# A change to a kernel

A Trainium2 kernel in raw Bass for eight cores. Each change is traced through the code before it is run; then its result is given, and at the end why.

## The inputs

From the reference program:

~~~python
kernel_name = 'mk_macaron_d1_jaxref_r8_aea259'
_drawn_inputs = setup_inputs
def setup_inputs(seed: int=0):
    np.random.seed(seed)
    _w = jnp.asarray
    def _L0_attn_setup():
        import jax, jax.numpy as jnp
        import numpy as np
        NUM_HEADS = 16
        key = jax.random.key(seed)
        ks = jax.random.split(key, 11)
        B, S, D = (4, 128, 128)
        M = 128
        hd = D // NUM_HEADS
        s = 0.02
        return {'x': jax.random.normal(ks[0], (B, S, D), jnp.float32), 'Wq': jax.random.normal(ks[1], (D, D), jnp.float32) * s, 'bq': jax.random.normal(ks[2], (D,), jnp.float32) * s, 'Wk': jax.random.normal(ks[3], (D, D), jnp.float32) * s, 'bk': jax.random.normal(ks[4], (D,), jnp.float32) * s, 'Wv': jax.random.normal(ks[5], (D, D), jnp.float32) * s, 'bv': jax.random.normal(ks[6], (D,), jnp.float32) * s, 'Wo': jax.random.normal(ks[7], (D, D), jnp.float32) * s, 'bo': jax.random.normal(ks[8], (D,), jnp.float32) * s, 'rel_k': jax.random.normal(ks[9], (2 * M + 1, hd), jnp.float32), 'rel_v': jax.random.normal(ks[10], (2 * M + 1, hd), jnp.float32)}
    _L0_attn_in = _L0_attn_setup()
    def _L0_ffn_setup():
        import jax, jax.numpy as jnp
        import numpy as np
        HIDDEN = 128
        INTER = 512
        key = jax.random.key(seed)
        k1, k2, k3, k4, k5 = jax.random.split(key, 5)
        hidden_states = jax.random.normal(k1, (4, 256, HIDDEN), dtype=jnp.float32)
        W1 = jax.random.normal(k2, (HIDDEN, INTER), dtype=jnp.float32) * (1.0 / np.sqrt(HIDDEN))
        b1 = jax.random.normal(k3, (INTER,), dtype=jnp.float32) * 0.02
        W2 = jax.random.normal(k4, (INTER, HIDDEN), dtype=jnp.float32) * (1.0 / np.sqrt(INTER))
        b2 = jax.random.normal(k5, (HIDDEN,), dtype=jnp.float32) * 0.02
        return {'hidden_states': hidden_states, 'W1': W1, 'b1': b1, 'W2': W2, 'b2': b2}
    _L0_ffn_in = _L0_ffn_setup()
    _d = {'L0_attn_x': _L0_attn_in['x'], 'L0_attn_Wq': _L0_attn_in['Wq'], 'L0_attn_bq': _L0_attn_in['bq'], 'L0_attn_Wk': _L0_attn_in['Wk'], 'L0_attn_bk': _L0_attn_in['bk'], 'L0_attn_Wv': _L0_attn_in['Wv'], 'L0_attn_bv': _L0_attn_in['bv'], 'L0_attn_Wo': _L0_attn_in['Wo'], 'L0_attn_bo': _L0_attn_in['bo'], 'L0_attn_rel_k': _L0_attn_in['rel_k'], 'L0_attn_rel_v': _L0_attn_in['rel_v'], 'L0_ffn_W1': _L0_ffn_in['W1'], 'L0_ffn_b1': _L0_ffn_in['b1'], 'L0_ffn_W2': _L0_ffn_in['W2'], 'L0_ffn_b2': _L0_ffn_in['b2']}
    _x0 = _d['L0_attn_x']
    _d['L0_attn_x'] = jax.random.normal(jax.random.fold_in(jax.random.key(seed), 1), (8, 512, 128), dtype=_x0.dtype)
    del _x0
    return _d
def setup_inputs(seed=0):
    import zlib
    import numpy as np
    out = dict(_drawn_inputs(seed))
    spreads = {}
    factors = {'L0_attn_Wq': 6.465,
     'L0_attn_bq': 8.0,
     'L0_attn_Wk': 8.0,
     'L0_attn_bk': 8.0,
     'L0_attn_Wv': 7.096,
     'L0_attn_bv': 8.0,
     'L0_attn_bo': 3.181,
     'L0_attn_rel_k': 5.117,
     'L0_ffn_b1': 5.104,
     'L0_ffn_b2': 3.433}
    for name, (base, spread) in spreads.items():
        noise = np.random.default_rng([zlib.crc32(name.encode()), seed]).standard_normal(out[name].shape)
        drawn = base * np.exp(spread * noise) if base else spread * noise
        out[name] = jnp.asarray(drawn.astype(out[name].dtype))
    for name, factor in factors.items():
        out[name] = (out[name] * factor).astype(out[name].dtype)
    return out
~~~

## The kernel

This version passes the check below. Parts that the changes do not touch are left out, as marked.

~~~python
from contextlib import ExitStack
import numpy as np
import concourse.bass as bass
from concourse import mybir
F32 = mybir.dt.float32
BF16 = mybir.dt.bfloat16
ALU = mybir.AluOpType
ACT = mybir.ActivationFunctionType
AX = mybir.AxisListType.X
CORES = 8
P = 128
S, D = 512, 128
H, HD = 16, 8
INTER = 512
REL = 128
NC = S // P
UQ = 32
UPG = P // UQ
UNITS = S // UQ
COLS = H * UQ
HALF_S = S // 2
EPS = 1e-5
SCALE = float(HD) ** -0.5
PAIRS = [(0, 0), (0, 1), (0, 2), (1, 0), (1, 1), (1, 2), (2, 0), (2, 1)]
PARTS = 3
NP = len(PAIRS)
Q_ROWS = [slice(0, 3), slice(3, 6), slice(6, 8)]
HALF = NP * HD
TR0, TRW = 512, 1024
NEARW = 2 * REL + 1
TV0 = 2 * P - 1
TVW = 3 * P
QUAD = 4
TILES = P // (QUAD * HD)
ROWQ = QUAD * TILES
SUM_ROW = 3 * HD
W_BUFS = 3
WARM_NORM, WARM_SPLIT, WARM_END = 3, 3, 2
def seat(h):
    return (h // 3, h % 3, 0) if h < 12 else (h - 12, 0, 1)
BY_QUADRANT = sorted(range(H), key=lambda h: (seat(h)[2], seat(h)[1], seat(h)[0]))
def small_constants():
    p = np.arange(P)
    ident = np.eye(P, dtype=np.float32)
# ... lines 45 to 67 left out
CW = small_constants().shape[1]
C_PART, C_OWN = P, P + PARTS
C_GATHER = C_OWN + 2 * QUAD
C_SEL = C_GATHER + 2 * (P + H)
SEL_K, SEL_R, SEL_N = 0, 6, 18
def build(nc, x, wqT, wkT, wvT, woT, bq, bk, bv, bo, relk_rows, relv_ext, w1, b1, w2, b2, cst, stk, out):
    with ExitStack() as ctx:
        def sb(name, shape, dt=F32):
            return ctx.enter_context(nc.sbuf_tensor(name, shape, dt))
        def ps(name, shape):
            return ctx.enter_context(nc.psum_tensor(name, shape, F32))
        def sem(name):
            return ctx.enter_context(nc.semaphore(name))
        stack_q = nc.dram_tensor("stack_q", (3, H, HD, NP, S), BF16).ap()
        w1_sb = sb("w1_sb", [P, INTER])
        w2_sb = sb("w2_sb", [P, NC, D])
        wq_sb, wk_sb, wv_sb, wo_sb = (sb(n, [P, D]) for n in ("wq_sb", "wk_sb", "wv_sb", "wo_sb"))
# ... lines 85 to 90 left out
        ident = cst_sb[:, 0:P]
# ... lines 92 to 100 left out
        x1 = sb("x1", [P, NC, D])
        xn3 = sb("xn3", [P, D])
        st4, mv4, rstd4 = sb("st4", [P, NC, 6]), sb("mv4", [P, NC, 2]), sb("rstd4", [P, NC])
# ... lines 104 to 116 left out
        mx = [sb(f"mx{i}", [P, COLS]) for i in range(2)]
        top = [sb(f"top{i}", [P, UPG]) for i in range(2)]
        mb = [sb(f"mb{i}", [P, COLS]) for i in range(2)]
        rown = sb("rown", [P, H, HALF])
        o_sb = sb("o_sb", [P, 2, P])
        rden, att, attT = sb("rden", [P, H]), sb("att", [P, P]), sb("attT", [P, P])
        xn4 = [w[0][:, 0, NC * i:NC * i + NC, :] for i in range(2)]
        xnT = [w[0][:, 1, 0:NC, :].rearrange("p m t -> p (m t)"), xn2T[:]]
        hT = w[0][:, 3].rearrange("p (i m) t -> p i (m t)", m=NC)
        def room(buf, sizes):
            flat, at = w[buf][:].rearrange("p c h q -> p (c h q)"), np.cumsum([0] + sizes)
            return [flat[:, int(a):int(z)] for a, z in zip(at, at[1:])]
        x_in, xb, relk_f, relk_rest, relk_mix, relk_part, kp, k_rest = room(
            1, [S, S, NEARW, NEARW, NEARW, NEARW, PARTS * S // 2, S])
        x_in, xb = (t.rearrange("p (c d) -> p c d", c=NC) for t in (x_in, xb))
# ... lines 132 to 135 left out
        ps_s = ps("ps_s", [P, NC * COLS])
        ps_x = ps("ps_x", [P, 4 * 512])
        ps_m = ps_x[:, 0:512]
        ps_r = ps_x[:, 512:1024]
        def ps_o(G):
            return ps_x[:, 1024:1536] if G < NC - 1 else ps_s[:, 3 * COLS:4 * COLS]
        def post(G, i, n=P):
            if G == NC - 1:
                bank = (ps_s[:, 2 * COLS:3 * COLS], ps_s[:, 0:COLS], ps_s[:, COLS:2 * COLS], ps_m)[i]
                return bank[:, 0:n]
            return ps_x[:, 1536 + P * i:1536 + P * i + n]
        x_loaded, cst_loaded, up_loaded, down_loaded = sem("x_loaded"), sem("cst_loaded"), sem("up_loaded"), sem("down_loaded")
        qkv_loaded, stk_loaded, relk_loaded = sem("qkv_loaded"), sem("stk_loaded"), sem("relk_loaded")
        late_loaded, tv_loaded = sem("late_loaded"), sem("tv_loaded")
        zeros_set, halves_set, zeroed, qeo_zeroed = sem("zeros_set"), sem("halves_set"), sem("zeroed"), sem("qeo_zeroed")
        ones_set, seats_set = sem("ones_set"), sem("seats_set")
        stats, var_made, rstds, xn_made = sem("stats"), sem("var_made"), sem("rstds"), sem("xn_made")
        transposed, xnT_made = sem("transposed"), sem("xnT_made")
        up_done, relu_done, down_done = sem("up_done"), sem("relu_done"), sem("down_done")
        half_made, xb_made, x1_made, x1_biased = sem("half_made"), sem("xb_made"), sem("x1_made"), sem("x1_biased")
        q_done, k_done, later_q_done, v_done = sem("q_done"), sem("k_done"), sem("later_q_done"), sem("v_done")
        k_part, q_part = [[sem(f"{n}_part{i}") for i in range(PARTS)] for n in "kq"]
        k_left, q_left, later_q, later_q_left = sem("k_left"), sem("q_left"), sem("later_q"), sem("later_q_left")
        q_low, even_odd = sem("q_low"), [sem("even_odd1"), sem("even_odd2")]
        tr_step = sem("tr_step")
# ... lines 161 to 180 left out
        x_t = x.rearrange("(t p) d -> p t d", p=P)
# ... lines 182 to 189 left out
        N_LATE = len(late_loads) + NC
        def at_least(e, s, n):
            if n > 0:
                e.wait_ge(s, n)
        def lay_values(n):
            src, dst = ps_o(0).rearrange("p (c h d) -> p c h d", c=NC, d=HD), (v_pad, v_far)[n]
            for place in range(4):
                lo, hi, step = (place, 12, 3) if place < 3 else (12, H, 1)
                c0 = HD * (place % 3)
                yield dst[:, :, lo:hi:step, c0:c0 + HD], src[:, :, lo:hi:step, :]
        LAST_HALVES = [slice(NC // 2, NC), slice(0, NC // 2)]
        CHUNK_HALVES = [((0, 1), (2, 3))] * (NC - 1) + [((2, 3), (0, 1))]
        LATER = [slice(P, 2 * P), slice(2 * P, S)]
        N_STORED = 16 * 3 * PARTS
# ... lines 204 to 211 left out
        K_SHARE = [4, 6]
        def cast_keys(copy, share, hf):
            pairs = (slice(0, K_SHARE[hf]), slice(K_SHARE[hf], H // 2))[share]
            bank = (ps_s, ps_x)[hf].rearrange("p (a s) -> p a s", s=HALF_S)
            return copy(k2[:, pairs, HALF_S * hf:HALF_S * (hf + 1)], bank[:, pairs])
        def load_queries(sp, g, pause=False):
            q = slice(P * g, P * g + P)
            for hp in range(2):
                rows = slice(HALF * hp, HALF * hp + HALF)
                if pause and hp:
                    sp.wait_ge(scored, NC * (UPG * (g - 1) + 1) + 2)
                sp.dma_start(qh[rows, g % 2].rearrange("r (a hp) q -> r hp a q", hp=2)[:, hp],
                             stack_q[0].rearrange("(a hp) d c s -> hp (d c) a s", hp=2)[hp][:, :, q]
                             ).then_inc(q_ready[g], 16)
                if pause:
                    sp.wait_ge(scored, NC * (UPG * (g - 1) + hp) + NC)
                sp.dma_start(qq[rows, g % 2], stack_q[1 + hp].rearrange("h d c s -> (d c) h s")[:, :, q]
                             ).then_inc(q_ready[g], 16)
        block = ctx.enter_context(nc.Block())
        @block.sync
        def _(sp):
            sp.dma_start(x_in, x_t).then_inc(x_loaded, 16)
            for loads, loaded in ((cst_loads, cst_loaded), (up_loads, up_loaded), (relk_loads, relk_loaded), (down_loads, down_loaded),
                                  ([(stk_f, stk)], stk_loaded), (qkv_loads, qkv_loaded), (tv_loads, tv_loaded), (late_loads, late_loaded)):
                for dst, src in loads:
                    sp.dma_start(dst, src).then_inc(loaded, 16)
            for c in range(NC):
                sp.dma_start(relv_far[:, c, :],
                             bass.AP(relv_ext.tensor, c // 2 * 2 * TV0 * HD, [[0, P], [1, HD]])).then_inc(late_loaded, 16)
            for n, cols in enumerate(LATER):
                for i, pairs in enumerate(Q_ROWS):
                    sp.wait_ge(even_odd[n], 2 * (i + 1))
                    for k, src in enumerate((qp, qe, qo)):
                        sp.dma_start(stack_q[k].rearrange("h d c s -> (h d) c s")[:, pairs, cols],
                                     src[:, i:i + 1, cols].to_broadcast([P, len(range(NP)[pairs]), cols.stop - cols.start])
                                     ).then_inc(q_stored, 16)
                if n == 0:
                    sp.wait_ge(q_stored, N_STORED)
                    load_queries(sp, 1)
            sp.wait_ge(q_stored, 2 * N_STORED)
            for g in range(2, NC):
                sp.wait_ge(scored, NC * UPG * (g - 1))
                load_queries(sp, g, pause=g == NC - 1)
            for G in range(NC):
                sp.wait_ge(fin_made, G + 1)
                sp.dma_start(out_t[G], out_sb[G][:]).then_inc(out_stored, 16)
            sp.wait_ge(out_stored, 16 * NC)
        @block.tensor
        def _(pe):
            def transpose_half(i, hf):
                for m in (2 * hf, 2 * hf + 1):
                    pe.wait_ge(xn_made, NC * i + m + 1)
                    bank = ps_s[:, HALF_S * hf:HALF_S * hf + HALF_S] if i else ps_x[:, 512 * hf:512 * hf + HALF_S]
                    mm = pe.transpose(bank[:, P * (m % 2):P * (m % 2) + P], xn4[i][:, m, :], ident)
                mm.then_inc(transposed, 1)
            def warm(n, bank):
                for _ in range(n):
                    pe.matmul(bank, zeros[:, 0:P], zeros[:], start=True, stop=True)
            def stack_queries(i):
                pe.wait_ge(q_part[i], 1)
                for beta in range(4):
                    for b in range(4):
                        mm = pe.matmul(ps_x[:, 512 * b + P * beta:512 * b + P * beta + P],
                                       stk_bf[32 * b:32 * b + 32, SEL_R + PARTS * beta + i, :], qp[32 * b:32 * b + 32, i, 0:P],
                                       start=(i == 0 and beta == 0), stop=(i == PARTS - 1 and beta == 3), skip_group_check=True)
                if i == PARTS - 1:
                    mm.then_inc(q_stacked, 1)
            def stack_keys(hf):
                for i in range(PARTS):
                    pe.wait_ge(k_part[i], hf + 1)
                    for al in range(2):
                        for b in range(4):
                            mm = pe.matmul((ps_s, ps_x)[hf][:, 512 * b + HALF_S * al:512 * b + HALF_S * (al + 1)],
                                           stk_bf[32 * b:32 * b + 32, SEL_K + PARTS * al + i, :],
                                           kp[32 * b:32 * b + 32, i, HALF_S * hf:HALF_S * (hf + 1)],
                                           start=(i == 0 and al == 0), stop=(i == PARTS - 1 and al == 1), skip_group_check=True)
                mm.then_inc(k_stacked, 1)
            def project_later_queries():
                pe.matmul(ps_r[:, 0:HALF_S], wq_sb[:], xnT[1][:, HALF_S:S], start=True, stop=True).then_inc(later_q_done, 1)
            def project_value_bias():
                pe.wait_ge(late_loaded, 16 * N_LATE)
                pe.matmul(ps_s[:, S:S + P], bv_sb[:].to_broadcast([P, P]), wo_sb[:],
                          start=True, stop=True).then_inc(bias_row_done, 1)
            def project_values():
                for c in range(NC):
                    mm = pe.matmul(ps_o(0)[:, P * c:P * c + P], xnT[1][:, P * c:P * c + P], wv_sb[:], start=True, stop=True)
                mm.then_inc(v_done, 1)
# ... lines 299 to 322 left out
            def turn(u):
                pe.wait_ge(maxed, u + 1)
                at_least(pe, max_copied, u)
                for b in range(UPG):
                    mm = pe.transpose(ps_m[:, P * b:P * b + P], mx[u % 2][:, P * b:P * b + P], ident)
                mm.then_inc(max_turned, 1)
            def spread_max(u):
                pe.wait_ge(top_made, u + 1)
                for b in range(UPG):
                    mm = pe.transpose(ps_m[:, P * b:P * b + P], top[u % 2][:, b:b + 1].to_broadcast([P, P]), ident)
                mm.then_inc(max_known, 1)
# ... lines 334 to 391 left out
            def turn_attention(G):
                pe.wait_ge(att_made, G + 1)
                pe.transpose(post(G, 2), att[:], ident).then_inc(att_turned, 1)
            def project(G):
                pe.wait_ge(attT_made, G + 1)
                pe.matmul(post(G, 0), attT[:], wo_sb[:], start=True, stop=True).then_inc(projected, 1)
            def transpose_x2(G):
                pe.wait_ge(xn3_made, G + 1)
                pe.transpose(post(G, 0), xn3[:], ident).then_inc(x2_transposed, 1)
            def up(G):
                pe.wait_ge(xn3T_made, G + 1)
                for i in range(NC):
                    mm = pe.matmul(post(G, i), w1_sb[:, P * i:P * i + P], xn3T[:], start=True, stop=True)
                    if i == NC - 1 or G == NC - 1:
                        mm.then_inc(x2_up_done, 1)
# ... lines 407 to 410 left out
                    if G == NC - 1:
                        pe.wait_ge((h3_made, h3_last)[i % 2], (G + 1, 1)[i % 2] + i // 2)
                    mm = pe.matmul(post(G, 0), h3T[G % 2][:, i, :], w2_sb[:, i, :], start=(i == 0), stop=(i == NC - 1))
                mm.then_inc(x2_down_done, 1)
            pe.wait_ge(zeros_set, 1)
            def first_up(hf, half):
                for i in (2 * half, 2 * half + 1):
                    mm = pe.matmul(ps_s[:, HALF_S * (NC * hf + i):HALF_S * (NC * hf + i + 1)], w1_sb[:, P * i:P * i + P],
                                   xnT[0][:, HALF_S * hf:HALF_S * (hf + 1)], start=True, stop=True)
                mm.then_inc(up_done, 1)
            def first_down(hf):
                pe.wait_ge(relu_done, hf + 1)
                for m in (2 * hf, 2 * hf + 1):
                    for i in range(NC):
                        mm = pe.matmul(ps_x[:, 512 * (2 + hf) + P * (m % 2):512 * (2 + hf) + P * (m % 2) + P],
                                       hT[:, i, P * m:P * m + P], w2_sb[:, i, :], start=(i == 0), stop=(i == NC - 1))
                mm.then_inc(down_done, 1)
            def project_keys(hf):
                pe.matmul(ps_s[:, S * (2 + hf):S * (2 + hf) + HALF_S], wk_sb[:],
                          xnT[1][:, HALF_S * hf:HALF_S * (hf + 1)], start=True, stop=True).then_inc(k_done, 1)
            pe.wait_ge(cst_loaded, 16)
            transpose_half(0, 0)
            pe.wait_ge(up_loaded, 16 * len(up_loads))
            pe.wait_ge(xnT_made, 1)
            first_up(0, 0)
            transpose_half(0, 1)
            first_up(0, 1)
            pe.wait_ge(xnT_made, 2)
            first_up(1, 0)
            pe.wait_ge(down_loaded, 16 * len(down_loads))
            first_down(0)
            first_up(1, 1)
            first_down(1)
            pe.wait_ge(qkv_loaded, 16 * len(qkv_loads))
            transpose_half(1, 0)
            pe.wait_ge(xnT_made, 3)
            pe.matmul(ps_s[:, S:S + HALF_S], wq_sb[:], xnT[1][:, 0:HALF_S], start=True, stop=True).then_inc(q_done, 1)
            project_keys(0)
            pe.wait_ge(stk_loaded, 16)
            pe.wait_ge(x1_made, 2)
            stack_queries(0)
            warm(WARM_NORM, ps_s[:, 3 * S:4 * S])
            stack_queries(1)
            transpose_half(1, 1)
            stack_queries(2)
            pe.wait_ge(xnT_made, 4)
            project_keys(1)
            pe.wait_ge(q_left, 1)
            project_value_bias()
            warm(WARM_SPLIT, ps_s[:, 0:S])
            pe.wait_ge(k_left, 2)
            pe.wait_ge(bias_row_made, 1)
            stack_keys(0)
            pe.wait_ge(q_cast_act, 2)
            pe.wait_ge(q_cast_dve, 2)
            stack_keys(1)
            pe.wait_ge(tr_step, TR_STEPS)
            pe.wait_ge(k_cast_act, 1)
            pe.wait_ge(k_cast_dve, 1)
# ... lines 470 to 589 left out
            down(2)
            down(3)
        @block.scalar
        def _(act):
            def copy_half(i, hf):
                act.wait_ge(transposed, 2 * i + hf + 1)
                bank = ps_s[:, HALF_S * hf:HALF_S * hf + HALF_S] if i else ps_x[:, 512 * hf:512 * hf + HALF_S]
                act.copy(xnT[i][:, HALF_S * hf:HALF_S * (hf + 1)], bank).then_inc(xnT_made, 1)
            def evacuate(t, pair):
                g, j = divmod(t, UPG)
                if j == 0 and pair == 0:
                    at_least(act, w_read, g - W_BUFS + 1)
                    if g == 2:
                        act.wait_ge(q_stored, 2 * N_STORED)
                act.wait_ge(scored, NC * t + 2 * pair + 2)
                dst = w[g % W_BUFS][:, 2 * pair:2 * pair + 2, :, UQ * j:UQ * j + UQ].rearrange("p c h q -> p (c h) q")
                src = ps_s[:, 2 * COLS * pair:2 * COLS * (pair + 1)].rearrange("p (a q) -> p a q", q=UQ)
                act.copy(dst, src).then_inc(evacuated, 1)
            def exponent(u, chunks=slice(0, NC)):
                g, j = divmod(u, UPG)
                second = int(chunks == LAST_HALVES[1])
# ... lines 611 to 613 left out
            def copy_max(u):
                act.wait_ge(max_known, u + 1)
                at_least(act, shifted, u - 1)
                act.copy(mb[u % 2][:], ps_m).then_inc(max_copied, 1)
            def copy_o(G):
                act.wait_ge(o_done, G + 1)
                at_least(act, compacted, G)
                act.copy(o_sb[:].rearrange("p r q -> p (r q)"), ps_o(G)[:, 0:2 * P]).then_inc(o_copied, 1)
            def copy_attention(G):
                act.wait_ge(att_turned, G + 1)
                at_least(act, projected, G)
                act.copy(attT[:], post(G, 2)).then_inc(attT_made, 1)
            def copy_x2(G):
                act.wait_ge(x2_transposed, G + 1)
                act.copy(xn3T[:], post(G, 0)).then_inc(xn3T_made, 1)
            def relu(G):
                act.wait_ge(x2_up_done, G + 1)
                for i in range(NC):
                    ins = act.activation(h3T[G % 2][:, i, :], post(G, i), ACT.Relu, bias=b1_sb[:, i:i + 1])
                ins.then_inc(h3_made, 1)
            def relu_last():
                for i in (0, 2):
                    act.wait_ge(x2_up_done, NC + i)
                    act.activation(h3T[(NC - 1) % 2][:, i, :], post(NC - 1, i), ACT.Relu,
                                   bias=b1_sb[:, i:i + 1]).then_inc(h3_made, 1)
            def first_relu(hf, half):
                act.wait_ge(up_done, 2 * hf + half + 1)
                for i in (2 * half, 2 * half + 1):
                    ins = act.activation(hT[:, i, HALF_S * hf:HALF_S * (hf + 1)],
                                         ps_s[:, HALF_S * (NC * hf + i):HALF_S * (NC * hf + i + 1)], ACT.Relu,
                                         bias=b1_sb[:, i:i + 1])
                if half == 1:
                    ins.then_inc(relu_done, 1)
            def table_edges(n):
                rows, a, z = slice(HALF * n, HALF * n + HALF), TR0 - REL + n, TR0 + REL + n
                act.copy(tr[rows, 0:a], tr[rows, a:a + 1].to_broadcast([HALF, a])).then_inc(tr_step, 1)
                act.copy(tr[rows, z + 1:TRW], tr[rows, z:z + 1].to_broadcast([HALF, TRW - z - 1])).then_inc(tr_step, 1)
            copy_half(0, 0)
            first_relu(0, 0)
            copy_half(0, 1)
            first_relu(0, 1)
            first_relu(1, 0)
            act.wait_ge(tr_step, 8)
            table_edges(0)
            first_relu(1, 1)
            table_edges(1)
            def upper_queries():
                act.wait_ge(q_done, 1)
                act.activation(qp[:, 0, 0:HALF_S], ps_s[:, S:S + HALF_S], ACT.Identity, bias=bq_sb[:, 0:1]).then_inc(q_part[0], 1)
            def middle_queries():
                act.wait_ge(q_left, 1)
                act.copy(qp[:, 1, 0:HALF_S], q_rest[:, 0:HALF_S]).then_inc(q_part[1], 1)
            def upper_keys(hf):
                act.wait_ge(k_done, hf + 1)
                act.activation(kp[:, 0, HALF_S * hf:HALF_S * (hf + 1)], ps_s[:, S * (2 + hf):S * (2 + hf) + HALF_S],
                               ACT.Identity, bias=bk_sb[:, 0:1]).then_inc(k_part[0], 1)
            def middle_keys(hf):
                cols = slice(HALF_S * hf, HALF_S * (hf + 1))
                act.wait_ge(k_left, hf + 1)
                act.copy(kp[:, 1, cols], k_rest[:, cols]).then_inc(k_part[1], 1)
            def query_cast(of_heads):
                act.wait_ge(q_stacked, 1)
                cast_queries(act.copy, 0, of_heads).then_inc(q_cast_act, 1)
            def key_cast(hf):
                act.wait_ge(k_stacked, hf + 1)
                cast_keys(act.copy, 0, hf).then_inc(k_cast_act, 1)
            def later_queries():
                act.wait_ge(later_q_done, 1)
                act.activation(q_rest[:, HALF_S:S], ps_r[:, 0:HALF_S], ACT.Identity, bias=bq_sb[:, 0:1]).then_inc(later_q, 1)
                act.wait_ge(later_q, 1)
                act.copy(qp[:, 0, HALF_S:S], q_rest[:, HALF_S:S]).then_inc(q_part[0], 1)
            def near_values():
                act.wait_ge(seats_set, 1)
                act.wait_ge(v_done, 1)
                for dst, src in lay_values(0):
                    act.copy(dst, src).then_inc(v_laid[0], 1)
            def later_middle():
                act.wait_ge(later_q_left, 1)
                act.copy(qp[:, 1, HALF_S:S], q_rest[:, HALF_S:S]).then_inc(q_part[1], 1)
            act.wait_ge(qkv_loaded, 16 * len(qkv_loads))
            copy_half(1, 0)
            upper_queries()
            upper_keys(0)
            middle_queries()
            copy_half(1, 1)
            middle_keys(0)
            act.wait_ge(zeroed, ZEROED)
            query_cast(True)
            upper_keys(1)
            act.wait_ge(bias_row_done, 1)
            act.copy(bias_row[:], ps_s[:, S:S + P]).then_inc(bias_row_made, 1)
            query_cast(False)
            middle_keys(1)
            key_cast(0)
            key_cast(1)
            evacuate(0, 0)
            evacuate(0, 1)
            evacuate(1, 0)
            later_queries()
# ... lines 713 to 788 left out
            copy_x2(2)
            relu(2)
            copy_x2(3)
            relu_last()
        @block.vector
        def _(dve):
            def moments(i, src, chunks):
                lo, hi = chunks[0], chunks[-1] + 1
                n0 = 2 * NC * i + 2 * lo
                for m in chunks:
                    dve.bn_stats(st4[:, m, :], src[:, m, :]).then_inc(stats, 1)
                for k, m in enumerate(chunks):
                    dve.wait_ge(stats, n0 + k + 1)
                    dve.bn_aggr(mv4[:, m, :], st4[:, m, :]).then_inc(stats, 1)
                dve.wait_ge(stats, n0 + 2 * len(chunks))
                dve.tensor_scalar(var4[:, lo:hi], mv4[:, lo:hi, 1], EPS, None, ALU.add).then_inc(var_made, 1)
            def normalise(i, src, chunks):
                dve.wait_ge(rstds, 2 * i + chunks[0] // 2 + 1)
                for m in chunks:
                    dve.tensor_scalar(xn4[i][:, m, :], src[:, m, :], mv4[:, m, 0:1], rstd4[:, m:m + 1],
                                      ALU.subtract, ALU.mult).then_inc(xn_made, 1)
            def first_residual(hf):
                dve.wait_ge(down_done, hf + 1)
                dve.wait_ge(xb_made, 1)
                dve.scalar_tensor_tensor(out=x1[:, 2 * hf:2 * hf + 2, :],
                                         in0=ps_x[:, 512 * (2 + hf):512 * (2 + hf) + HALF_S].rearrange("p (m d) -> p m d", m=2),
                                         scalar=0.5, in1=xb[:, 2 * hf:2 * hf + 2, :],
                                         op0=ALU.mult, op1=ALU.add).then_inc(x1_made, 1)
            def left_queries():
                dve.wait_ge(q_part[0], 1)
                dve.scalar_tensor_tensor(out=q_rest[:, 0:HALF_S], in0=ps_s[:, S:S + HALF_S], scalar=bq_sb[:, 0:1],
                                         in1=qp[:, 0, 0:HALF_S], op0=ALU.add, op1=ALU.subtract).then_inc(q_left, 1)
            def left_keys(hf):
                cols = slice(HALF_S * hf, HALF_S * (hf + 1))
                dve.wait_ge(k_part[0], hf + 1)
                dve.scalar_tensor_tensor(out=k_rest[:, cols], in0=ps_s[:, S * (2 + hf):S * (2 + hf) + HALF_S],
                                         scalar=bk_sb[:, 0:1], in1=kp[:, 0, cols],
                                         op0=ALU.add, op1=ALU.subtract).then_inc(k_left, 1)
            def lower_queries():
                dve.wait_ge(q_part[1], 1)
                dve.tensor_tensor(qp[:, 2, 0:P], q_rest[:, 0:P], qp[:, 1, 0:P], ALU.subtract).then_inc(q_part[2], 1)
            def lower_keys():
                dve.wait_ge(k_part[1], 1)
                dve.tensor_tensor(kp[:, 2, 0:HALF_S], k_rest[:, 0:HALF_S], kp[:, 1, 0:HALF_S], ALU.subtract).then_inc(k_part[2], 1)
            def query_cast(of_heads):
                dve.wait_ge(q_stacked, 1)
                cast_queries(dve.tensor_copy, 1, of_heads).then_inc(q_cast_dve, 1)
            def key_cast(hf):
                dve.wait_ge(k_stacked, hf + 1)
                cast_keys(dve.tensor_copy, 1, hf).then_inc(k_cast_dve, 1)
# ... lines 839 to 867 left out
            def unit_max(t):
                dve.wait_ge(mtmp_made, t + 2)
                at_least(dve, max_turned, t - 1)
                dve.tensor_tensor(mx[t % 2][:], mtmp[:, 0].rearrange("p h q -> p (h q)"),
                                  mtmp[:, 1].rearrange("p h q -> p (h q)"), ALU.max).then_inc(maxed, 1)
            def top_of(u):
                dve.wait_ge(max_turned, u + 1)
                at_least(dve, max_known, u - 1)
                dve.reduce_max(top[u % 2][:], ps_m.rearrange("p (b k) -> p b k", b=UPG), axis=AX).then_inc(top_made, 1)
# ... lines 877 to 883 left out
            def invert_sums(G):
                dve.wait_ge(compacted, G + 1)
                at_least(dve, att_made, G)
                dve.reciprocal(rden[:], post(G, 0, P + H)[:, P:P + H]).then_inc(rden_made, 1)
# ... lines 888 to 893 left out
            def second_residual(G):
                dve.wait_ge(projected, G + 1)
                dve.wait_ge(x1_biased, 1)
                dve.tensor_tensor(x2[G][:], post(G, 0), x1[:, G, :], ALU.add).then_inc(x2_made, 1)
            def second_moments(G):
# ... lines 899 to 902 left out
                dve.wait_ge(x2_stats, 2 * G + 2)
                dve.tensor_scalar(var[:], mv[:, 1:2], EPS, None, ALU.add).then_inc(x2_var, 1)
            def second_norm(G):
                dve.wait_ge(x2_rstd, G + 1)
                at_least(dve, x2_transposed, G)
                dve.tensor_scalar(xn3[:], x2[G][:], mv[:, 0:1], rstd[:, 0:1],
                                  ALU.subtract, ALU.mult).then_inc(xn3_made, 1)
            def finish(G):
                dve.wait_ge(x2_down_done, G + 1)
                dve.wait_ge(x2_biased, G + 1)
                dve.scalar_tensor_tensor(out=out_sb[G][:], in0=post(G, 0), scalar=0.5, in1=x2[G][:],
                                         op0=ALU.mult, op1=ALU.add).then_inc(fin_made, 1)
            dve.memset(zeros[:], 0.0).then_inc(zeros_set, 1)
            dve.memset(qh[:, 0].rearrange("p h q -> p (h q)").bitcast(F32), 0.0).then_inc(zeroed, 1)
            dve.memset(qq[:, 0].rearrange("p h q -> p (h q)").bitcast(F32), 0.0).then_inc(zeroed, 1)
            dve.wait_ge(x_loaded, 16)
            halves = [range(0, 2), range(2, 4)]
            for half in halves:
                moments(0, x_in, half)
            for half in halves:
                normalise(0, x_in, half)
            dve.wait_ge(cst_loaded, 16)
            dve.wait_ge(relk_loaded, 16)
            dve.tensor_copy(relk_part, relk_f).then_inc(tr_step, 1)
            dve.wait_ge(tr_step, 1)
            dve.tensor_tensor(relk_rest, relk_f, relk_part, ALU.subtract).then_inc(tr_step, 1)
            dve.tensor_scalar(relk_mix, relk_part, part[:, 0:1], None, ALU.mult).then_inc(tr_step, 1)
            dve.wait_ge(tr_step, 3)
            dve.tensor_copy(relk_part, relk_rest).then_inc(tr_step, 1)
            dve.wait_ge(tr_step, 4)
            dve.tensor_tensor(relk_rest, relk_rest, relk_part, ALU.subtract).then_inc(tr_step, 1)
            dve.scalar_tensor_tensor(out=relk_mix, in0=relk_part, scalar=part[:, 1:2], in1=relk_mix,
                                     op0=ALU.mult, op1=ALU.add).then_inc(tr_step, 1)
            dve.wait_ge(tr_step, 6)
            for n in range(2):
                rows, j0 = slice(HALF * n, HALF * n + HALF), TR0 - REL + n
                dve.scalar_tensor_tensor(out=tr[rows, j0:j0 + NEARW], in0=relk_rest[rows], scalar=part[rows, 2:3],
                                         in1=relk_mix[rows], op0=ALU.mult, op1=ALU.add).then_inc(tr_step, 1)
            first_residual(0)
            dve.wait_ge(x1_made, 1)
            moments(1, x1, halves[0])
            normalise(1, x1, halves[0])
            first_residual(1)
            dve.wait_ge(x1_made, 2)
            moments(1, x1, halves[1])
            dve.wait_ge(qkv_loaded, 16 * len(qkv_loads))
            left_queries()
            normalise(1, x1, halves[1])
            lower_queries()
            left_keys(0)
            query_cast(True)
            lower_keys()
            left_keys(1)
            query_cast(False)
            key_cast(0)
            key_cast(1)
            def bias_x1():
                dve.wait_ge(bias_summed, 1)
                dve.tensor_tensor(x1[:], x1[:], bo_sb[:].unsqueeze(1).to_broadcast([P, NC, D]), ALU.add).then_inc(x1_biased, 1)
            def relu_rest():
                for i in (1, 3):
                    dve.wait_ge(x2_up_done, NC + i)
                    dve.tensor_scalar(h3T[(NC - 1) % 2][:, i, :], post(NC - 1, i), b1_sb[:, i:i + 1], 0.0, ALU.add,
                                      ALU.max).then_inc(h3_last, 1)
# ... lines 967 to 1063 left out
        def _(pool):
            def root(norm, lo, hi):
                pool.wait_ge(var_made, norm)
                pool.tensor_tensor(rstd4[:, lo:hi], var4[:, lo:hi], minus_half[:, lo:hi], ALU.pow).then_inc(rstds, 1)
            def later_block(n):
                cols = LATER[n]
                for i in range(PARTS):
                    pool.wait_ge(q_part[i] if i < 2 else q_low, n + 1)
                    for k, dst in enumerate((qe, qo)):
                        pool.tensor_copy(dst[:, i, cols].rearrange("p (s two) -> p s two", two=2)[:, :, k],
                                         qp[:, i, cols].rearrange("p (s two) -> p s two", two=2)[:, :, k]
                                         ).then_inc(even_odd[n], 1)
                    if i == 1:
                        pool.tensor_tensor(qp[:, 2, cols], q_rest[:, cols], qp[:, 1, cols], ALU.subtract).then_inc(q_low, 1)
            pool.memset(minus_half[:], -0.5).then_inc(halves_set, 1)
            pool.memset(v_pad[:], 0.0).then_inc(ones_set, 1)
            pool.memset(v_far[:], 0.0).then_inc(ones_set, 1)
            pool.wait_ge(halves_set, 1)
            for hf in range(2):
                root(1 + hf, 2 * hf, 2 * hf + 2)
            pool.wait_ge(xn_made, NC)
            pool.memset(qh[:, 1].rearrange("p h q -> p (h q)").bitcast(F32), 0.0).then_inc(zeroed, 1)
            pool.wait_ge(down_loaded, 16 * len(down_loads))
            pool.tensor_scalar(b2_half[:], b2_sb[:], 0.5, None, ALU.mult).then_inc(half_made, 1)
            pool.wait_ge(half_made, 1)
            pool.wait_ge(x_loaded, 16)
            pool.tensor_tensor(xb, x_in, b2_half[:].unsqueeze(1).to_broadcast([P, NC, D]),
                               ALU.add).then_inc(xb_made, 1)
            pool.wait_ge(ones_set, 2)
            for dst in (v_pad, v_far):
                for place in range(4):
                    lo, hi, step = (place, 12, 3) if place < 3 else (12, H, 1)
                    c1 = SUM_ROW + place % 3
                    ins = pool.memset(dst[:, :, lo:hi:step, c1:c1 + 1], 1.0)
            ins.then_inc(seats_set, 1)
            for dst in (qe, qo):
                pool.memset(dst.rearrange("p i s -> p (i s)").bitcast(F32), 0.0).then_inc(qeo_zeroed, 1)
# ... lines 1101 to 1110 left out
            def later_left():
                pool.wait_ge(later_q, 1)
                pool.wait_ge(q_part[0], 2)
                pool.tensor_tensor(q_rest[:, HALF_S:S], q_rest[:, HALF_S:S], qp[:, 0, HALF_S:S],
                                   ALU.subtract).then_inc(later_q_left, 1)
            def root_x2(G):
                pool.wait_ge(x2_var, G + 1)
                pool.tensor_tensor(rstd[:], var[:], minus_half[:, 0:1], ALU.pow).then_inc(x2_rstd, 1)
            def bias_x2(G):
                pool.wait_ge(xn3_made, G + 1)
                pool.tensor_tensor(x2[G][:], x2[G][:], b2_half[:], ALU.add).then_inc(x2_biased, 1)
# ... lines 1122 to 1131 left out
TR_STEPS = 12
ZEROED = 3
def kernel(**inputs):
# ... lines 1135 to 1137 left out
    def rows(v):
        return np.broadcast_to(v, (P, v.shape[0]))
# ... lines 1140 to 1150 left out
    args = [nc.dram_tensor(k, v.shape, mybir.dt.from_np(v.dtype), kind="ExternalInput").ap()
            for k, v in maps[0].items()]
    out = nc.dram_tensor("out", (S, D), F32, kind="ExternalOutput").ap()
# ... lines 1154 to 1157 left out
~~~

## The check

Each version is built for the chip and then run in the instruction-level simulator with its race detector on. The run must end, and the outputs must be finite and agree with the reference within bounds. A version can fail by a data race, a semaphore race, a deadlock, NaN or inf, wrong values, a read of memory that it has not written, or a refusal by the build. The simulator fills memory that was never written with NaN and refuses most reads of bytes that still belong to an earlier tile. The race detector takes semaphore waits and drains, with what follows from them, as order. Queue order serves between TensorE's matmuls and transposes, except in the row-tile case below; on another engine it does not order a compute instruction's write after an earlier compute instruction's read, whatever the distance. It also counts as data races, when nothing orders them, two engines on one PSUM bank and 32-partition quadrant, reads included; two matmuls from different row tiles of one tiling mode into one bank and quadrant; and two Pool instructions in which different Q7 cores both read or both write the same 16 partitions, the cores being counted from each operand's start partition. A wait on an engine's compute instruction covers its earlier compute instructions. Most reads of SBUF or PSUM bytes last written under another tensor's name are refused, padding included.

## Change 1, to the kernel above

~~~diff
--- before.py
+++ after.py
@@ -35,7 +35,7 @@
 ROWQ = QUAD * TILES
 SUM_ROW = 3 * HD
 W_BUFS = 3
-WARM_NORM, WARM_SPLIT, WARM_END = 3, 3, 2
+WARM_NORM, WARM_SPLIT, WARM_END = (2, 3, 1), 4, 2
 def seat(h):
     return (h // 3, h % 3, 0) if h < 12 else (h - 12, 0, 1)
 BY_QUADRANT = sorted(range(H), key=lambda h: (seat(h)[2], seat(h)[1], seat(h)[0]))
@@ -120,7 +120,7 @@
         rown = sb("rown", [P, H, HALF])
         o_sb = sb("o_sb", [P, 2, P])
         rden, att, attT = sb("rden", [P, H]), sb("att", [P, P]), sb("attT", [P, P])
-        xn4 = [w[0][:, 0, NC * i:NC * i + NC, :] for i in range(2)]
+        xc4 = [w[0][:, 0, NC * i:NC * i + NC, :] for i in range(2)]
         xnT = [w[0][:, 1, 0:NC, :].rearrange("p m t -> p (m t)"), xn2T[:]]
         hT = w[0][:, 3].rearrange("p (i m) t -> p i (m t)", m=NC)
         def room(buf, sizes):
@@ -139,6 +139,10 @@
         ps_r = ps_x[:, 512:1024]
         def ps_o(G):
             return ps_x[:, 1024:1536] if G < NC - 1 else ps_s[:, 3 * COLS:4 * COLS]
+        def norm_banks(i, hf):
+            if i == 0:
+                return ps_x[:, 512 * hf:512 * hf + HALF_S], ps_x[:, 512 * hf + HALF_S:512 * (hf + 1)]
+            return ps_s[:, HALF_S * hf:HALF_S * (hf + 1)], ps_s[:, S * (hf + 1) + HALF_S:S * (hf + 2)]
         def post(G, i, n=P):
             if G == NC - 1:
                 bank = (ps_s[:, 2 * COLS:3 * COLS], ps_s[:, 0:COLS], ps_s[:, COLS:2 * COLS], ps_m)[i]
@@ -149,8 +153,9 @@
         late_loaded, tv_loaded = sem("late_loaded"), sem("tv_loaded")
         zeros_set, halves_set, zeroed, qeo_zeroed = sem("zeros_set"), sem("halves_set"), sem("zeroed"), sem("qeo_zeroed")
         ones_set, seats_set = sem("ones_set"), sem("seats_set")
-        stats, var_made, rstds, xn_made = sem("stats"), sem("var_made"), sem("rstds"), sem("xn_made")
-        transposed, xnT_made = sem("transposed"), sem("xnT_made")
+        stats, var_made, rstds, xc_made = sem("stats"), sem("var_made"), sem("rstds"), sem("xc_made")
+        transposed, xcT_made = sem("transposed"), sem("xcT_made")
+        rstd_known, xnT_made = sem("rstd_known"), sem("xnT_made")
         up_done, relu_done, down_done = sem("up_done"), sem("relu_done"), sem("down_done")
         half_made, xb_made, x1_made, x1_biased = sem("half_made"), sem("xb_made"), sem("x1_made"), sem("x1_biased")
         q_done, k_done, later_q_done, v_done = sem("q_done"), sem("k_done"), sem("later_q_done"), sem("v_done")
@@ -230,7 +235,8 @@
         block = ctx.enter_context(nc.Block())
         @block.sync
         def _(sp):
-            sp.dma_start(x_in, x_t).then_inc(x_loaded, 16)
+            for hf in range(2):
+                sp.dma_start(x_in[:, 2 * hf:2 * hf + 2], x_t[:, 2 * hf:2 * hf + 2]).then_inc(x_loaded, 16)
             for loads, loaded in ((cst_loads, cst_loaded), (up_loads, up_loaded), (relk_loads, relk_loaded), (down_loads, down_loaded),
                                   ([(stk_f, stk)], stk_loaded), (qkv_loads, qkv_loaded), (tv_loads, tv_loaded), (late_loads, late_loaded)):
                 for dst, src in loads:
@@ -260,10 +266,15 @@
         def _(pe):
             def transpose_half(i, hf):
                 for m in (2 * hf, 2 * hf + 1):
-                    pe.wait_ge(xn_made, NC * i + m + 1)
-                    bank = ps_s[:, HALF_S * hf:HALF_S * hf + HALF_S] if i else ps_x[:, 512 * hf:512 * hf + HALF_S]
-                    mm = pe.transpose(bank[:, P * (m % 2):P * (m % 2) + P], xn4[i][:, m, :], ident)
+                    pe.wait_ge(xc_made, NC * i + m + 1)
+                    mm = pe.transpose(norm_banks(i, hf)[0][:, P * (m % 2):P * (m % 2) + P], xc4[i][:, m, :], ident)
                 mm.then_inc(transposed, 1)
+            def spread_root(i, hf):
+                pe.wait_ge(rstds, 2 * i + hf + 1)
+                for m in (2 * hf, 2 * hf + 1):
+                    mm = pe.transpose(norm_banks(i, hf)[1][:, P * (m % 2):P * (m % 2) + P],
+                                      rstd4[:, m:m + 1].to_broadcast([P, P]), ident)
+                mm.then_inc(rstd_known, 1)
             def warm(n, bank):
                 for _ in range(n):
                     pe.matmul(bank, zeros[:, 0:P], zeros[:], start=True, stop=True)
@@ -414,6 +425,7 @@
                 mm.then_inc(x2_down_done, 1)
             pe.wait_ge(zeros_set, 1)
             def first_up(hf, half):
+                pe.wait_ge(xnT_made, hf + 1)
                 for i in (2 * half, 2 * half + 1):
                     mm = pe.matmul(ps_s[:, HALF_S * (NC * hf + i):HALF_S * (NC * hf + i + 1)], w1_sb[:, P * i:P * i + P],
                                    xnT[0][:, HALF_S * hf:HALF_S * (hf + 1)], start=True, stop=True)
@@ -425,40 +437,46 @@
                         mm = pe.matmul(ps_x[:, 512 * (2 + hf) + P * (m % 2):512 * (2 + hf) + P * (m % 2) + P],
                                        hT[:, i, P * m:P * m + P], w2_sb[:, i, :], start=(i == 0), stop=(i == NC - 1))
                 mm.then_inc(down_done, 1)
+            def project_first_queries():
+                pe.wait_ge(xnT_made, 3)
+                pe.matmul(ps_s[:, S:S + HALF_S], wq_sb[:], xnT[1][:, 0:HALF_S], start=True, stop=True).then_inc(q_done, 1)
             def project_keys(hf):
+                pe.wait_ge(xnT_made, 2 + hf + 1)
                 pe.matmul(ps_s[:, S * (2 + hf):S * (2 + hf) + HALF_S], wk_sb[:],
                           xnT[1][:, HALF_S * hf:HALF_S * (hf + 1)], start=True, stop=True).then_inc(k_done, 1)
             pe.wait_ge(cst_loaded, 16)
             transpose_half(0, 0)
+            spread_root(0, 0)
             pe.wait_ge(up_loaded, 16 * len(up_loads))
-            pe.wait_ge(xnT_made, 1)
             first_up(0, 0)
             transpose_half(0, 1)
+            spread_root(0, 1)
             first_up(0, 1)
-            pe.wait_ge(xnT_made, 2)
             first_up(1, 0)
+            first_up(1, 1)
             pe.wait_ge(down_loaded, 16 * len(down_loads))
             first_down(0)
-            first_up(1, 1)
             first_down(1)
             pe.wait_ge(qkv_loaded, 16 * len(qkv_loads))
+            warm(WARM_NORM[0], ps_x[:, 0:S])
             transpose_half(1, 0)
-            pe.wait_ge(xnT_made, 3)
-            pe.matmul(ps_s[:, S:S + HALF_S], wq_sb[:], xnT[1][:, 0:HALF_S], start=True, stop=True).then_inc(q_done, 1)
+            spread_root(1, 0)
+            warm(WARM_NORM[1], ps_x[:, 0:S])
+            project_first_queries()
             project_keys(0)
+            transpose_half(1, 1)
+            spread_root(1, 1)
             pe.wait_ge(stk_loaded, 16)
             pe.wait_ge(x1_made, 2)
             stack_queries(0)
-            warm(WARM_NORM, ps_s[:, 3 * S:4 * S])
+            warm(WARM_NORM[2], ps_s[:, 3 * S:4 * S])
             stack_queries(1)
-            transpose_half(1, 1)
+            project_keys(1)
             stack_queries(2)
-            pe.wait_ge(xnT_made, 4)
-            project_keys(1)
             pe.wait_ge(q_left, 1)
+            pe.wait_ge(k_left, 2)
             project_value_bias()
             warm(WARM_SPLIT, ps_s[:, 0:S])
-            pe.wait_ge(k_left, 2)
             pe.wait_ge(bias_row_made, 1)
             stack_keys(0)
             pe.wait_ge(q_cast_act, 2)
@@ -593,8 +611,7 @@
         def _(act):
             def copy_half(i, hf):
                 act.wait_ge(transposed, 2 * i + hf + 1)
-                bank = ps_s[:, HALF_S * hf:HALF_S * hf + HALF_S] if i else ps_x[:, 512 * hf:512 * hf + HALF_S]
-                act.copy(xnT[i][:, HALF_S * hf:HALF_S * (hf + 1)], bank).then_inc(xnT_made, 1)
+                act.copy(xnT[i][:, HALF_S * hf:HALF_S * (hf + 1)], norm_banks(i, hf)[0]).then_inc(xcT_made, 1)
             def evacuate(t, pair):
                 g, j = divmod(t, UPG)
                 if j == 0 and pair == 0:
@@ -636,27 +653,20 @@
                     act.wait_ge(x2_up_done, NC + i)
                     act.activation(h3T[(NC - 1) % 2][:, i, :], post(NC - 1, i), ACT.Relu,
                                    bias=b1_sb[:, i:i + 1]).then_inc(h3_made, 1)
-            def first_relu(hf, half):
-                act.wait_ge(up_done, 2 * hf + half + 1)
-                for i in (2 * half, 2 * half + 1):
+            for hf in range(2):
+                copy_half(0, hf)
+            for hf in range(2):
+                for i in range(NC):
+                    act.wait_ge(up_done, 2 * hf + i // 2 + 1)
                     ins = act.activation(hT[:, i, HALF_S * hf:HALF_S * (hf + 1)],
                                          ps_s[:, HALF_S * (NC * hf + i):HALF_S * (NC * hf + i + 1)], ACT.Relu,
                                          bias=b1_sb[:, i:i + 1])
-                if half == 1:
-                    ins.then_inc(relu_done, 1)
-            def table_edges(n):
+                ins.then_inc(relu_done, 1)
+            act.wait_ge(tr_step, 8)
+            for n in range(2):
                 rows, a, z = slice(HALF * n, HALF * n + HALF), TR0 - REL + n, TR0 + REL + n
                 act.copy(tr[rows, 0:a], tr[rows, a:a + 1].to_broadcast([HALF, a])).then_inc(tr_step, 1)
                 act.copy(tr[rows, z + 1:TRW], tr[rows, z:z + 1].to_broadcast([HALF, TRW - z - 1])).then_inc(tr_step, 1)
-            copy_half(0, 0)
-            first_relu(0, 0)
-            copy_half(0, 1)
-            first_relu(0, 1)
-            first_relu(1, 0)
-            act.wait_ge(tr_step, 8)
-            table_edges(0)
-            first_relu(1, 1)
-            table_edges(1)
             def upper_queries():
                 act.wait_ge(q_done, 1)
                 act.activation(qp[:, 0, 0:HALF_S], ps_s[:, S:S + HALF_S], ACT.Identity, bias=bq_sb[:, 0:1]).then_inc(q_part[0], 1)
@@ -694,16 +704,16 @@
             copy_half(1, 0)
             upper_queries()
             upper_keys(0)
+            copy_half(1, 1)
             middle_queries()
-            copy_half(1, 1)
             middle_keys(0)
+            upper_keys(1)
             act.wait_ge(zeroed, ZEROED)
             query_cast(True)
-            upper_keys(1)
             act.wait_ge(bias_row_done, 1)
             act.copy(bias_row[:], ps_s[:, S:S + P]).then_inc(bias_row_made, 1)
+            middle_keys(1)
             query_cast(False)
-            middle_keys(1)
             key_cast(0)
             key_cast(1)
             evacuate(0, 0)
@@ -792,21 +802,25 @@
             relu_last()
         @block.vector
         def _(dve):
-            def moments(i, src, chunks):
+            def token_stats(i, src, chunks):
+                for m in chunks:
+                    dve.bn_stats(st4[:, m, :], src[:, m, :]).then_inc(stats, 1)
+            def moments(i, chunks):
                 lo, hi = chunks[0], chunks[-1] + 1
                 n0 = 2 * NC * i + 2 * lo
-                for m in chunks:
-                    dve.bn_stats(st4[:, m, :], src[:, m, :]).then_inc(stats, 1)
                 for k, m in enumerate(chunks):
                     dve.wait_ge(stats, n0 + k + 1)
                     dve.bn_aggr(mv4[:, m, :], st4[:, m, :]).then_inc(stats, 1)
                 dve.wait_ge(stats, n0 + 2 * len(chunks))
                 dve.tensor_scalar(var4[:, lo:hi], mv4[:, lo:hi, 1], EPS, None, ALU.add).then_inc(var_made, 1)
-            def normalise(i, src, chunks):
-                dve.wait_ge(rstds, 2 * i + chunks[0] // 2 + 1)
+            def centre(i, src, chunks):
                 for m in chunks:
-                    dve.tensor_scalar(xn4[i][:, m, :], src[:, m, :], mv4[:, m, 0:1], rstd4[:, m:m + 1],
-                                      ALU.subtract, ALU.mult).then_inc(xn_made, 1)
+                    dve.tensor_scalar(xc4[i][:, m, :], src[:, m, :], mv4[:, m, 0:1], None, ALU.subtract).then_inc(xc_made, 1)
+            def normalise(i, hf):
+                dve.wait_ge(xcT_made, 2 * i + hf + 1)
+                dve.wait_ge(rstd_known, 2 * i + hf + 1)
+                cols = xnT[i][:, HALF_S * hf:HALF_S * (hf + 1)]
+                dve.tensor_tensor(cols, cols, norm_banks(i, hf)[1], ALU.mult).then_inc(xnT_made, 1)
             def first_residual(hf):
                 dve.wait_ge(down_done, hf + 1)
                 dve.wait_ge(xb_made, 1)
@@ -915,12 +929,14 @@
             dve.memset(zeros[:], 0.0).then_inc(zeros_set, 1)
             dve.memset(qh[:, 0].rearrange("p h q -> p (h q)").bitcast(F32), 0.0).then_inc(zeroed, 1)
             dve.memset(qq[:, 0].rearrange("p h q -> p (h q)").bitcast(F32), 0.0).then_inc(zeroed, 1)
-            dve.wait_ge(x_loaded, 16)
             halves = [range(0, 2), range(2, 4)]
-            for half in halves:
-                moments(0, x_in, half)
-            for half in halves:
-                normalise(0, x_in, half)
+            for hf in range(2):
+                dve.wait_ge(x_loaded, 16 * (hf + 1))
+                token_stats(0, x_in, halves[hf])
+                moments(0, halves[hf])
+                centre(0, x_in, halves[hf])
+            for hf in range(2):
+                normalise(0, hf)
             dve.wait_ge(cst_loaded, 16)
             dve.wait_ge(relk_loaded, 16)
             dve.tensor_copy(relk_part, relk_f).then_inc(tr_step, 1)
@@ -940,19 +956,23 @@
                                          in1=relk_mix[rows], op0=ALU.mult, op1=ALU.add).then_inc(tr_step, 1)
             first_residual(0)
             dve.wait_ge(x1_made, 1)
-            moments(1, x1, halves[0])
-            normalise(1, x1, halves[0])
+            token_stats(1, x1, halves[0])
+            moments(1, halves[0])
+            centre(1, x1, halves[0])
             first_residual(1)
             dve.wait_ge(x1_made, 2)
-            moments(1, x1, halves[1])
+            token_stats(1, x1, halves[1])
+            normalise(1, 0)
+            moments(1, halves[1])
+            centre(1, x1, halves[1])
             dve.wait_ge(qkv_loaded, 16 * len(qkv_loads))
             left_queries()
-            normalise(1, x1, halves[1])
+            normalise(1, 1)
+            left_keys(0)
             lower_queries()
-            left_keys(0)
-            query_cast(True)
             lower_keys()
             left_keys(1)
+            query_cast(True)
             query_cast(False)
             key_cast(0)
             key_cast(1)
@@ -1081,12 +1101,11 @@
             pool.wait_ge(halves_set, 1)
             for hf in range(2):
                 root(1 + hf, 2 * hf, 2 * hf + 2)
-            pool.wait_ge(xn_made, NC)
             pool.memset(qh[:, 1].rearrange("p h q -> p (h q)").bitcast(F32), 0.0).then_inc(zeroed, 1)
             pool.wait_ge(down_loaded, 16 * len(down_loads))
             pool.tensor_scalar(b2_half[:], b2_sb[:], 0.5, None, ALU.mult).then_inc(half_made, 1)
             pool.wait_ge(half_made, 1)
-            pool.wait_ge(x_loaded, 16)
+            pool.wait_ge(x_loaded, 32)
             pool.tensor_tensor(xb, x_in, b2_half[:].unsqueeze(1).to_broadcast([P, NC, D]),
                                ALU.add).then_inc(xb_made, 1)
             pool.wait_ge(ones_set, 2)
~~~

### Trace

1. The diff, hunk by hunk.
- `WARM_NORM` becomes the tuple (2, 3, 1) and `WARM_SPLIT` becomes 4.
- `xn4` becomes `xc4`, with the same bytes of `w[0]`.
- `norm_banks(i, hf)` is new. It names a bank half for the transposed data and another for the spread root, in `ps_x` banks 0 and 1 or `ps_s` banks 0, 1 and 2.
- Semaphores: `xn_made` becomes `xc_made`; `xcT_made` and `rstd_known` are new; `xnT_made` moves from ACT to DVE.
- SP: the load of `x_in` becomes two DMAs on `x_loaded`.
- PE: `spread_root` is new, waits move into `first_up` and `project_keys`, and the order changes around `first_down`, `transpose_half(1, 1)` and `project_keys(1)`.
- ACT: `copy_half` increments `xcT_made`; the relu and table edges are regrouped; query and key steps are reordered.
- DVE: `token_stats`, `moments`, `centre` and a multiplying `normalise`; a new order.
- Pool: `wait_ge(xn_made, NC)` is gone, and the wait before `xb` is now 32.

2. The split load. SP runs `for hf in range(2): sp.dma_start(x_in[:, 2 * hf:2 * hf + 2], ...).then_inc(x_loaded, 16)` with no wait between trips. DMA 0 fills chunks 0 and 1; DMA 1 fills chunks 2 and 3. Both are in flight on one semaphore, whose final value is 32.

DVE runs `dve.wait_ge(x_loaded, 16 * (hf + 1))`: 16 on the first trip, 32 on the second. Can only DMA 0 meet the 16? Each transfer has 128 partitions, so it spreads over 16 engines, each adding 1 when its share lands. A count of 16 can be 15 from DMA 0 and 1 from DMA 1. The Trainium skill's page on DMA bandwidth and descriptors says exactly this: with two DMAs in flight on one semaphore, a threshold for the earlier one can be met by the later one's early completions. Being issued from one queue gives no FIFO completion.

Does another wait hold DMA 1 back? The SP stream has nothing before it. The DVE instructions ahead of the wait are three memsets, which have no tie to SP. The first wait can therefore be met by different increments, and `token_stats(0, x_in, halves[0])` may read chunks 0 and 1 before they land. This is a semaphore race at DVE's first wait on data.

3. The other counts on multi-DMA semaphores, for comparison. `q_stored` is waited at `N_STORED` = 144 before the second block's DMAs are issued, so that partial wait is closed by `sp.wait_ge(q_stored, N_STORED)`. `up_loaded` and `down_loaded` are waited at `16 * len(...)`, the whole total. Pool's new `wait_ge(x_loaded, 32)` is also the whole total and sound. Only the 16 is partial.

4. First normalisation, `ps_x` banks. `norm_banks(0, 0)` gives `ps_x[:, 0:256]` and `ps_x[:, 256:512]`, both in bank 0. PE does `transpose_half(0, 0)`, raising `transposed` to 1, then `spread_root(0, 0)` after `pe.wait_ge(rstds, 1)`. ACT's `copy_half(0, 0)` waits `transposed` >= 1 and reads columns 0:256.

Is ACT's read ordered against PE's write of columns 256:512? `rstds` reaches 1 from Pool after `var_made` 1, which DVE raises; ACT is in neither chain. ACT waits only for the transposes before the spread. So PE writes bank 0 while ACT may read bank 0, on all four quadrants. The PSUM page of the Trainium skill counts disjoint columns of one bank as a collision. That is a second fault, a data race, and hf = 1 repeats it in bank 1.

5. Second normalisation, `ps_s` banks. For hf = 0 the data goes to bank 0 and the root to bank 1 columns 256:512, so ACT's `copy_half(1, 0)` does not meet `spread_root(1, 0)`. The query matmul in bank 1 comes after `xnT_made` 3, which follows DVE's read of bank 1. That pair is ordered.

For hf = 1 the root goes to `ps_s[:, 1280:1536]`, bank 2. `project_keys(0)` writes `ps_s[:, 1024:1280]`, also bank 2, and raises `k_done` to 1. ACT's `upper_keys(0)` then reads bank 2. PE goes on to `spread_root(1, 1)`, which needs `xc_made` 8 and `rstds` 4. Both come from DVE's `centre` and Pool, ahead of `left_queries`, so neither carries ACT's progress. This is a third unordered pair in one bank.

6. DVE against ACT in bank 2: `normalise(1, 1)` waits `xcT_made` 4, from `copy_half(1, 1)`, which ACT runs after `upper_keys(0)`. This pair is ordered by that wait.

7. Arithmetic. `centre` subtracts the mean per token; the transpose puts features on partitions and tokens on columns. Transposing `rstd4[:, m:m + 1].to_broadcast([P, P])` gives, in every partition, token t's root at column t. The product is the normalised, transposed input. The tensor_tensor has one PSUM input and one SBUF input, both legal. Values would be right if the order held.

8. Reuse of small tiles. `moments(1, ...)` rewrites `mv4` after `centre(0)` read it; `dve.wait_ge(down_done, 1)` goes through PE's waits on `xc_made`, which covers it. Pool rewrites `rstd4` at `var_made` 3, after `first_down(0)`, behind `spread_root(0, 1)` on PE. Both close. `stats`: for i = 1, hf = 1, n0 = 12; bn_stats give 13 and 14, and the waits are 13, 14, 16, matching.

9. Deadlock. PE's `first_up(0, 0)` needs `xnT_made` 1. DVE reaches `normalise(0, 0)` after both centres, which need only the loads. `first_down(0)` needs `relu_done` 1, raised after `up_done` 2. In the second part, `upper_queries` needs `q_done`, from `project_first_queries`; DVE's `normalise(1, 0)` comes before `left_queries`. `project_value_bias` needs `k_left` 2, from `left_keys(1)` after `upper_keys(1)`, and that ACT step precedes ACT's wait on `bias_row_done`. No cycle shows.

10. The removed Pool wait. The memset of `qh[:, 1]` no longer waits for the normalised input. The declaration of `qh` is in left-out lines, so any aliasing stays undecided and carries no weight.

11. Weighing. Three places break ordering: `x_loaded` >= 16 with two DMAs in flight, the `ps_x` banks 0 and 1 collision, and the `ps_s` bank 2 collision. Neither of the first two depends on an unseen line. The `x_loaded` wait is met first, before any transpose exists, and it is precisely a wait that different increments can meet. The forecast is a semaphore race there, with the bank conflict of step 4 as the nearest alternative.

Verdict before the run: it fails with a semaphore race (chance of passing: 3 in 100).

### Result

The version failed with a semaphore race.

~~~text
SemaphoreRace: DVE (I-2814) waits for semaphore $100 x_loaded >= 16, which can be met by SP (I-52) (incremented it to 16) and also by SP (I-53) (incremented it to 32): on hardware the wait may pass after either.
~~~

## Trying a fix

Step 2 found it: SP's I-52 and I-53 are the two halves of `x_in`, and either can feed DVE's I-2814 at `x_loaded` >= 16. Each half needs its own semaphore. Steps 4 and 5 hold too: ACT must be ordered around `spread_root` in shared banks.

~~~diff
--- before.py
+++ after.py
@@ -143,5 +143,5 @@
             if i == 0:
                 return ps_x[:, 512 * hf:512 * hf + HALF_S], ps_x[:, 512 * hf + HALF_S:512 * (hf + 1)]
-            return ps_s[:, HALF_S * hf:HALF_S * (hf + 1)], ps_s[:, S * (hf + 1) + HALF_S:S * (hf + 2)]
+            return ps_s[:, HALF_S * hf:HALF_S * (hf + 1)], (ps_s[:, S + HALF_S:2 * S], ps_s[:, 0:HALF_S])[hf]
         def post(G, i, n=P):
             if G == NC - 1:
@@ -150,4 +150,5 @@
             return ps_x[:, 1536 + P * i:1536 + P * i + n]
         x_loaded, cst_loaded, up_loaded, down_loaded = sem("x_loaded"), sem("cst_loaded"), sem("up_loaded"), sem("down_loaded")
+        x_rest_loaded = sem("x_rest_loaded")
         qkv_loaded, stk_loaded, relk_loaded = sem("qkv_loaded"), sem("stk_loaded"), sem("relk_loaded")
         late_loaded, tv_loaded = sem("late_loaded"), sem("tv_loaded")
@@ -237,5 +238,6 @@
         def _(sp):
             for hf in range(2):
-                sp.dma_start(x_in[:, 2 * hf:2 * hf + 2], x_t[:, 2 * hf:2 * hf + 2]).then_inc(x_loaded, 16)
+                sp.dma_start(x_in[:, 2 * hf:2 * hf + 2], x_t[:, 2 * hf:2 * hf + 2]
+                             ).then_inc((x_loaded, x_rest_loaded)[hf], 16)
             for loads, loaded in ((cst_loads, cst_loaded), (up_loads, up_loaded), (relk_loads, relk_loaded), (down_loads, down_loaded),
                                   ([(stk_f, stk)], stk_loaded), (qkv_loads, qkv_loaded), (tv_loads, tv_loaded), (late_loads, late_loaded)):
@@ -612,4 +614,5 @@
             def copy_half(i, hf):
                 act.wait_ge(transposed, 2 * i + hf + 1)
+                act.wait_ge(rstd_known, 2 * i + hf + 1)
                 act.copy(xnT[i][:, HALF_S * hf:HALF_S * (hf + 1)], norm_banks(i, hf)[0]).then_inc(xcT_made, 1)
             def evacuate(t, pair):
@@ -932,5 +935,5 @@
             halves = [range(0, 2), range(2, 4)]
             for hf in range(2):
-                dve.wait_ge(x_loaded, 16 * (hf + 1))
+                dve.wait_ge((x_loaded, x_rest_loaded)[hf], 16)
                 token_stats(0, x_in, halves[hf])
                 moments(0, halves[hf])
@@ -1106,5 +1109,6 @@
             pool.tensor_scalar(b2_half[:], b2_sb[:], 0.5, None, ALU.mult).then_inc(half_made, 1)
             pool.wait_ge(half_made, 1)
-            pool.wait_ge(x_loaded, 32)
+            pool.wait_ge(x_loaded, 16)
+            pool.wait_ge(x_rest_loaded, 16)
             pool.tensor_tensor(xb, x_in, b2_half[:].unsqueeze(1).to_broadcast([P, NC, D]),
                                ALU.add).then_inc(xb_made, 1)
~~~

Each load semaphore now has one DMA, so 16 means that half landed. ACT's copy waits for `rstd_known`, after the spread into its bank. The last root moves to bank 0, whose columns 0:256 are free once `xnT_made` reaches 3, and leaves bank 2 to the keys. The new wait closes no cycle, since the spread needs only Pool and DVE. The remaining risks are one more semaphore and the unprinted lines behind the removed Pool wait and the reordered casts. Chance of passing: 82 in 100.

The patched version passed the check.

The run confirms the patch as a whole; no hunk was run alone, and it was not run on a chip. It cures the load fault and keeps the split. ACT's copies no longer overlap the root spreads. `copy_half(1, 0)` did not need that: its root is in another bank. The sentence above that "the spread needs only Pool and DVE" is false. On PE, `spread_root(0, 1)` follows `first_up(0, 0)`, whose `xnT_made` 1 needs ACT's `copy_half(0, 0)`. For i = 1 the spread also follows ACT's relus, and `spread_root(1, 1)` follows `copy_half(1, 0)` too. Each of these ACT steps comes before the copy that waits for that spread, so no cycle closes.

## Why change 1 failed

The rule that decides the case is in the Trainium skill's DMA page: only the full 16 of a transfer means that its data has landed, and where two transfers in flight share a semaphore, a count of 16 can hold increments of both. A chip could be harmed too, since the page reports stale reads measured on trn2 from this pattern (this kernel: not run). The kernel before the change had one DMA on `x_loaded`, so its 16 was the whole count.

The trace in hindsight. The forecast was right, and step 2 decided it.
Step 3 says "Only the 16 is partial"; `N_STORED` = 144 is also partial, of 288, and is guarded because SP waits for it before issuing the second block.
Step 5 says "neither carries ACT's progress"; `normalise(1, 0)` waits for `xcT_made` 3, so `centre` of chunks 2 and 3 carries ACT up to `copy_half(1, 0)`, though not `upper_keys(0)`. The bank 2 pair stays unordered.
The second faults of steps 4 and 5 are not in the patched version: ACT's copy waits for `rstd_known`, and the last root goes to `ps_s` bank 0. That they would be reported is not run.
Step 8 on `rstd4` and step 10 on `qh` rest partly on left-out lines.

To carry over. When one DMA is split into several that are in flight together, check every wait on their shared semaphore: a threshold below the total does not tell which transfer has landed, unless a wait separates their issue.
